# A change to a kernel

A Trainium2 kernel in raw Bass. Each change is traced through the code before it is run; then its result is given, and at the end why.

## The inputs

From the reference program:

~~~python
kernel_name = 'mk_conv_seq_d4_conv_nhwc96_r2_2deded'
~~~

The reference program's inputs, by name, type and shape:

~~~text
x: float32 [8, 64, 64, 48]
L0_conv_w_qkv: float32 [48, 144]
L0_conv_b_qkv: float32 [144]
L0_conv_w_ln: float32 [48, 48]
L0_conv_b_ln: float32 [48]
L0_conv_bn_gamma: float32 [48]
L0_conv_bn_beta: float32 [48]
L0_conv_bn_mean: float32 [48]
L0_conv_bn_var: float32 [48]
L0_conv_w1: float32 [1, 1, 96, 96]
L0_conv_b1: float32 [96]
L0_conv_w2: float32 [3, 3, 96, 96]
L0_conv_b2: float32 [96]
L0_conv_w3: float32 [1, 1, 96, 48]
L0_conv_b3: float32 [48]
L1_conv_dw_kernel: float32 [3, 3, 1, 48]
L1_conv_dw_bias: float32 [48]
L1_conv_pw_kernel: float32 [1, 1, 48, 48]
L1_conv_pw_bias: float32 [48]
L1_conv_gamma: float32 [48]
L1_conv_beta: float32 [48]
L1_conv_moving_mean: float32 [48]
L1_conv_moving_var: float32 [48]
L2_conv_Wr: float32 [48, 4]
L2_conv_br: float32 [4]
L2_conv_Wpw: float32 [4, 48, 192]
L2_conv_bpw: float32 [4, 192]
L2_conv_Wdw: float32 [4, 3, 3, 192]
L2_conv_bdw: float32 [4, 192]
L2_conv_Wpwl: float32 [4, 192, 48]
L2_conv_bpwl: float32 [4, 48]
L2_conv_g1: float32 [192]
L2_conv_b1: float32 [192]
L2_conv_m1: float32 [192]
L2_conv_v1: float32 [192]
L2_conv_g2: float32 [192]
L2_conv_b2: float32 [192]
L2_conv_m2: float32 [192]
L2_conv_v2: float32 [192]
L2_conv_g3: float32 [48]
L2_conv_b3: float32 [48]
L2_conv_m3: float32 [48]
L2_conv_v3: float32 [48]
L3_conv_dw_kernel: float32 [3, 3, 1, 48]
L3_conv_dw_bias: float32 [48]
L3_conv_pw_kernel: float32 [1, 1, 48, 48]
L3_conv_pw_bias: float32 [48]
L3_conv_gamma: float32 [48]
L3_conv_beta: float32 [48]
L3_conv_moving_mean: float32 [48]
L3_conv_moving_var: float32 [48]
~~~

## The kernel

This version passes the check below. Parts that the changes do not touch are left out, as marked.

~~~python
from contextlib import ExitStack
import concourse.bass as bass
from concourse import mybir
F32 = mybir.dt.float32
F32R = mybir.dt.float32r
ALU = mybir.AluOpType
ACT = mybir.ActivationFunctionType
AX = mybir.AxisListType
IMAGES, H, W, C = 8, 64, 64, 48
C2 = 2 * C
TOKENS = H * W
PAIRS = H // 2
HALF = TOKENS // 2
WQ = 4
RUN = W // WQ
EXPERTS = 4
M = 192
M1 = 128
M2 = M - M1
TAPS = 9
WP = W + 2
BANK = 512
CHUNKS = TOKENS // BANK
PCHUNKS = HALF // BANK
ROWS = BANK // W
Q_AT, X_AT, K_AT, TOK = 0, C, 2 * C, 3 * C + 1
SUMS = 2 * C + 1
BN_EPS = 1e-3
SLOPE = 0.2
T_VAR, T_GAMMA, T_MEAN, T_BETA = 0, 4, 8, 12
L0, L1, L3, L2 = 0, 1, 2, 3
T_BLN, T_B3, T_B2, T_DWB1, T_PWB1, T_DWB3, T_PWB3 = 16, 17, 18, 19, 20, 21, 22
T_S1, T_S3, T_BPWL = 23, 35, 47
T_ROWS = 51
U_VAR, U_GAMMA, U_MEAN, U_BETA, U_BPW, U_BDW, U_WDW = 0, 2, 4, 6, 8, 12, 16
U_ROWS = U_WDW + EXPERTS * TAPS
Y_DW, Y_DWB, Y_B1, Y_B3 = 0, 2 * TAPS, 2 * TAPS + 2, 2 * TAPS + 4
Y_ALL = Y_B3 + 1
E_BOTTOM, E_OTHER, E_ALL = M1, M1 + M2, M1 + 3 * M2
# ... lines 40 to 43 left out
    def bank(self, k):
        return self.banks[k % 2]
    def take(self, pe, image, k):
        sem, each, nth = self.readers[k - 2]
        if k >= 2:
            pe.wait_ge(sem, image * each + nth)
        elif not isinstance(image, int) or image > 0:
            pe.wait_ge(sem, image * each)
        return self.banks[k % 2]
# ... lines 53 to 56 left out
        self.engine, self.image, self.k = engine, image, 0
# ... lines 58 to 63 left out
def columns(ap, offset, dims):
    return bass.AP(ap.tensor, ap.offset + offset, [list(ap.ap[0])] + [list(d) for d in dims])
# ... lines 66 to 68 left out
def conv_chain_kernel(nc, a, out):
    ctx = ExitStack()
    with ctx:
# ... lines 72 to 79 left out
        col96 = sb("col96", [C2, T_ROWS])
# ... lines 81 to 86 left out
        inv96, shift96 = sb("inv96", [C2, 4]), sb("shift96", [C2, 4])
# ... lines 88 to 99 left out
        w2_h, w2_l = sb("w2_h", [C2, TAPS, C2], F32R), sb("w2_l", [C2, TAPS, C2], F32R)
        w3eo = sb("w3eo", [C2, 2, C2])
        b2s = sb("b2s", [C2, 1])
# ... lines 103 to 115 left out
        prod, dyn = sb("prod", [128, Y_ALL, EXPERTS]), sb("dyn", [128, Y_ALL])
        wk, ew = sb("wk", [C2, E_ALL]), sb("ew", [C2, 2, E_ALL])
# ... lines 118 to 120 left out
        xcm = sb("xcm", [C2 + 1, RUN * 128])
        xq = sb("xq", [C2 + 1, 2, BANK])
        y1 = sb("y1", [C2, 2, BANK])
        y1_h, y1_l = sb("y1_h", [C2, H + 2, WP], F32R), sb("y1_l", [C2, H + 2, WP], F32R)
        y2 = [t[0:C2, :, :].rearrange("p a n -> p (a n)") for t in (xq, y1)]
        v = sb("v", [C2, 2, BANK])
        a_h = {n: sb(f"a_h{n}", [C2, PAIRS + 2, WP], F32R) for n in (L1, L3)}
        a_l = {n: sb(f"a_l{n}", [C2, PAIRS + 2, WP], F32R) for n in (L1, L3)}
        b_h, b_l = y1_h[:, 1:PAIRS + 1, :], y1_l[:, 1:PAIRS + 1, :]
        x2 = sb("x2", [C2, HALF])
# ... lines 131 to 142 left out
        banks = [ctx.enter_context(nc.psum_tensor(f"bank{n}", [128, BANK], F32)) for n in range(8)]
# ... lines 144 to 147 left out
        conv1_done, conv2_done, w3_done, l1_done = (sem(n) for n in ("conv1_done", "conv2_done", "w3_done", "l1_done"))
        rw_done, expand_done, project_done, l3_done, outt_done = (sem(n) for n in ("rw_done", "expand_done", "project_done", "l3_done", "outt_done"))
# ... lines 150 to 153 left out
        xq_ready, y1_slope, y1_max, y1h_ready, y1l_ready = (sem(n) for n in ("xq_ready", "y1_slope", "y1_max", "y1h_ready", "y1l_ready"))
        y2_slope, y2_ready, v_ready, ah1_ready, al1_ready = (sem(n) for n in ("y2_slope", "y2_ready", "v_ready", "ah1_ready", "al1_ready"))
        b1_copied, b3_copied = sem("b1_copied"), sem("b3_copied")
        x2_ready, mean_ready, rwz_ready, rw_ready = (sem(n) for n in ("x2_ready", "mean_ready", "rwz_ready", "rw_ready"))
        h1_ready, tap1_ready, h2_ready = (sem(n) for n in ("h1_ready", "tap1_ready", "h2_ready"))
        v3_affine, v3_ready, ah3_ready, al3_ready = (sem(n) for n in ("v3_affine", "v3_ready", "ah3_ready", "al3_ready"))
        sync_waits = sem("sync_waits")
        outc_ready, ot_ready, stored = sem("outc_ready"), sem("ot_ready"), sem("stored")
# ... lines 162 to 171 left out
        B_W3, B_L1, B_RW, B_HALO, B_E = 0, 4, 8, 9, 10
        ring_b = Ring(banks[2:4], [(v_ready, PCHUNKS, n + 1) for n in range(PCHUNKS)]
                      + [(x2_ready, PCHUNKS, n + 1) for n in range(PCHUNKS)]
                      + [(rwz_ready, 1, 1), (h1_ready, 14, 2)]
                      + [(h1_ready, 14, n + 3) for n in range(12)])
        C_1, C_2 = 0, 8
        ring_c = Ring(banks[4:6], [(y1_max, CHUNKS, n + 1) for n in range(CHUNKS)]
                      + [(y2_ready, CHUNKS, n + 1) for n in range(CHUNKS)])
        D_P, D_L3, D_OUT = 0, 4, 8
        ring_d = Ring(banks[6:8], [(v3_affine, PCHUNKS, n + 1) for n in range(PCHUNKS)]
                      + [(outc_ready, PCHUNKS, n + 1) for n in range(PCHUNKS)]
                      + [(ot_ready, 4, n + 1) for n in range(4)])
        UNIT_ROWS = 2 * ROWS
# ... lines 185 to 191 stand in the diff
                return h1b, dwb[:, r0:r0 + UNIT_ROWS, :], 1, r0
            r0 = (n - OTHER_UNITS) * UNIT_ROWS
            return h1a, dwa[:, r0:r0 + UNIT_ROWS, :], 0, r0
        def tap_input(n, t):
            src, _, _, r0 = unit(n)
            return src[:, r0 + t // 3:r0 + t // 3 + UNIT_ROWS, t % 3:t % 3 + W]
        def tap_of_step(s):
            pair, rest = divmod(s, 2 * (TAPS - 1))
# ... lines 200 to 209 stand in the diff
        def flat2(name):
            return a[name]
        bn_names = {L0: ("L0_conv_bn_var", "L0_conv_bn_gamma", "L0_conv_bn_mean", "L0_conv_bn_beta"),
                    L1: ("L1_conv_moving_var", "L1_conv_gamma", "L1_conv_moving_mean", "L1_conv_beta"),
                    L3: ("L3_conv_moving_var", "L3_conv_gamma", "L3_conv_moving_mean", "L3_conv_beta"),
                    L2: ("L2_conv_v3", "L2_conv_g3", "L2_conv_m3", "L2_conv_b3")}
        def both(r0, rows, src):
            load(tab96[r0:r0 + rows, :].rearrange("r (a c) -> r a c", a=2), twice(src))
# ... lines 218 to 243 left out
        for r0, rows, src in ((U_BPW, EXPERTS, a["L2_conv_bpw"]), (U_BDW, EXPERTS, a["L2_conv_bdw"]),
                              (U_WDW, EXPERTS * TAPS, a["L2_conv_Wdw"].rearrange("e h w m -> (e h w) m"))):
# ... lines 246 to 249 left out
        for par in range(2):
# ... lines 251 to 270 left out
        def y1_tokens(k):
            return columns(y1[:, :, :], (k % 2) * BANK, [[WQ, PAIRS], [1, WQ], [128, 4]])
        def y1_view(tile, k):
            par, i0 = k // 4, 4 * (k % 4)
            return columns(tile[:, :, :], (1 + par) * WP + 1 + i0, [[2 * WP, PAIRS], [RUN, WQ], [1, 4]])
        def tokens(at, outer=()):
            return columns(tok[:, :, :, :], at, [*outer, [TOK, 2 * RUN], [1, C]])
        def token(par, i, at, n):
            return tok[:, par, i, at:at + n]
        def after(engine, semaphore, value):
            if not isinstance(value, int) or value > 0:
# ... lines 282 to 289 stand in the diff
            for n, tile in enumerate(cleared_tiles):
                nc.vector.memset(tile[:], 0.0).then_inc(cleared, 1)
            steps = [0]
            def step(instruction, name=None):
# ... lines 294 to 296 left out
                if name is not None:
# ... lines 298 to 311 left out
            for tile in (y1_h, y1_l, a_h[L1], a_l[L1], a_h[L3], a_l[L3], h1b):
                rows = tile.shape[1]
# ... lines 314 to 388 left out
            def norms_end(image):
# ... lines 390 to 394 left out
                nc.vector.tensor_tensor(q, q, columns(r[:, :, :], 0, [[1, 2 * RUN], [0, C]]), ALU.mult).then_inc(q_scaled, 1)
# ... lines 396 to 409 left out
            def depthwise(image, s0, s1):
                for s in range(s0, s1):
                    n, t = tap_of_step(s)
                    _, dst, c, _ = unit(n)
                    if t == 1:
                        dve.wait_ge(tap1_ready, UNITS * image + n + 1)
                    else:
                        dve.wait_ge(tap_step, TAP_STEPS * image + s - 1)
                    at = Y_DW + c * TAPS + t
                    nc.vector.scalar_tensor_tensor(out=dst, in0=tap_input(n, t), scalar=dyn[:, at:at + 1],
                                                   in1=dst, op0=ALU.mult, op1=ALU.add).then_inc(tap_step, 1)
            def conv1_out(image, f):
                after(dve, l3_done, PCHUNKS * (image - 1))
                for k in range(CHUNKS):
                    dve.wait_ge(y1_slope, CHUNKS * image + k + 1)
# ... lines 425 to 468 stand in the diff
                dve.wait_ge(mean_sum, f + 1)
                nc.vector.tensor_scalar(mean_b[:, :], ones[0:C2, :], mean[:, 0:1], 1.0 / TOKENS, ALU.mult, ALU.mult)\
                    .then_inc(mean_ready, 1)
            def route(f):
                dve.wait_ge(rw_done, f + 1)
                nc.vector.tensor_tensor(rwz[:, :], ring_b.bank(B_RW)[:, 0:EXPERTS], br[:, :], ALU.add).then_inc(rwz_ready, 1)
            def mix(chain, dst, src):
                chain(nc.vector.tensor_scalar(dst, src[:, 0, :], rw[0:dst.shape[0], 0:1], None, ALU.mult))
                for e in range(1, EXPERTS):
                    chain(nc.vector.scalar_tensor_tensor(out=dst, in0=src[:, e, :], scalar=rw[0:dst.shape[0], e:e + 1],
                                                         in1=dst, op0=ALU.mult, op1=ALU.add))
            def mix_weights(f):
# ... lines 481 to 486 left out
                nc.vector.tensor_scalar(ew[:, 0, :], wk[:, :], mask_par[:, 0:1], None, ALU.mult)
                weight_chain(nc.vector.tensor_scalar(ew[:, 1, :], wk[:, :], mask_par[:, 1:2], None, ALU.mult))
# ... lines 489 to 494 left out
                for half in range(2):
                    nc.vector.tensor_scalar(pc[:, 1 + half, C:C2], pk[:, 1, :], mask_half[:, half:half + 1], None, ALU.mult)\
                        .then_inc(pc_ready, 1)
# ... lines 498 to 518 stand in the diff
            conv1_weights(0)
            conv1_out(0, None)
            iteration(0, 1, None)
# ... lines 522 to 528 stand in the diff
                sp.sem_inc(sync_waits, 1)
        def load_x(sp, image, transposed_images, projected_images):
            src = a["x"][image].rearrange("(j b) (q i) c -> b q j i c", b=2, q=WQ)
            wait(sp, project_done, PCHUNKS * projected_images)
            by_column = xa.rearrange("p (i b c) -> p b i c", b=2, c=C)
            for n in range(2 * WQ):
                par, q = n % 2, n // 2
                sp.dma_start(by_column[q::WQ, par], src[par, q]).then_inc(xa_loaded, 16)
            wait(sp, xqt_done, CHUNKS * transposed_images)
            for n in range(2 * WQ):
                par, q = n % 2, n // 2
                sp.dma_start(tok[q::WQ, par, :, X_AT:X_AT + C], src[par, q]).then_inc(x_loaded, 16)
        def copy_beside(sp, n, copied):
            for hi_or_lo in ((b_h, a_h[n]), (b_l, a_l[n])):
                dst, src = (t[:, :, :].bitcast(F32) for t in hi_or_lo)
                sp.dma_start(dst[0:C, :, :], src[0:C, 2:PAIRS + 2, :]).then_inc(copied, 16)
                sp.dma_start(dst[C:C2, :, :], src[C:C2, 0:PAIRS, :]).then_inc(copied, 16)
        def store(sp, image):
            wait(sp, ot_ready, 4 * image + 4)
            dst = out[image].rearrange("(j b) (q i) c -> q j b (i c)", b=2, q=WQ)
            for q in range(WQ):
                sp.dma_start(dst[q], ot[q::WQ, :].rearrange("p (b n) -> p b n", b=2)).then_inc(stored, 16)
        def beside_l1(sp, f):
            wait(sp, ah1_ready, PCHUNKS * f + PCHUNKS)
            wait(sp, al1_ready, PCHUNKS * f + PCHUNKS)
            wait(sp, conv2_done, CHUNKS * f + CHUNKS)
            wait(sp, l3_done, PCHUNKS * (f - 1))
            copy_beside(sp, L1, b1_copied)
        def beside_l3(sp, b, l1_images):
            wait(sp, ah3_ready, PCHUNKS * b + PCHUNKS)
            wait(sp, al3_ready, PCHUNKS * b + PCHUNKS)
            wait(sp, l1_done, PCHUNKS * l1_images)
            copy_beside(sp, L3, b3_copied)
        @block.sync
        def _(sp):
            load_x(sp, 0, 0, 0)
            for dst, src in loads[0:6]:
                sp.dma_start(dst, src).then_inc(loaded, 16)
            sp.wait_ge(cleared, len(cleared_tiles))
            for dst, src in loads[6::2]:
                sp.dma_start(dst, src).then_inc(loaded, 16)
            sp.wait_ge(prep_dve, marks["placed"])
            for dst, src in placements:
                sp.dma_start(dst, src).then_inc(prep_dma, 16)
# ... lines 573 to 585 left out
            sp.wait_ge(stored, 16 * WQ * IMAGES)
        @block.gpsimd
        def _(pool):
# ... lines 589 to 595 left out
            def scale_k(image):
# ... lines 597 to 599 left out
                nc.gpsimd.tensor_tensor(k, k, columns(u[:, :, :], 2 * RUN, [[1, 2 * RUN], [0, C]]), ALU.mult).then_inc(k_scaled, 1)
            def split_y1(image):
                for k in range(CHUNKS):
                    pool.wait_ge(y1h_ready, CHUNKS * image + k + 1)
                    nc.gpsimd.tensor_tensor(y1_view(y1_l, k), y1_tokens(k), y1_view(y1_h, k).bitcast(F32),
                                            ALU.subtract).then_inc(y1l_ready, 1)
# ... lines 606 to 611 left out
        def _(pe):
# ... lines 613 to 627 left out
            for n, (layer, t) in enumerate(((L1, T_DWB1), (L3, T_DWB3))):
                nc.tensor.matmul(banks[7][0:C2, n:n + 1], pw[layer][0:C, :, :].rearrange("p a c -> p (a c)"), col96[0:C, t:t + 1], start=True, stop=True).then_inc(prep_pe, 1)
            pe.wait_ge(prep_dve, marks["all"])
            pe.wait_ge(prep_dma, 16 * len(placements))
            def attention_scores(image):
                pe.wait_ge(xa_loaded, 32 * WQ * (image + 1))
                for n in range(4):
                    bank = ring_a.take(pe, image, A_XT + n)
                    for m in range(4):
                        i = 4 * n + m
                        last = nc.tensor.transpose(bank[0:C2, m * 128:(m + 1) * 128],
                                                   xa[:, i * C2:(i + 1) * C2], ident[:, :])
                    last.then_inc(xt_done, 1)
                for n in range(8):
# ... lines 642 to 644 left out
                    for m in range(2):
                        i = 2 * n + m
                        last = nc.tensor.matmul(bank[:, m * 2 * C2:(m + 1) * 2 * C2], xcm[:, i * 128:(i + 1) * 128],
                                                qkw[:, :], start=True, stop=True)
                    last.then_inc(qk_done, 1)
            def attention_sums(image):
                bank = ring_a.take(pe, image, A_G)
                pe.wait_ge(x_loaded, 32 * WQ * (image + 1))
                pe.wait_ge(k_scaled, image + 1)
                for par in range(2):
                    for i in range(RUN):
                        first, final = par == 0 and i == 0, par == 1 and i == RUN - 1
                        last = nc.tensor.matmul(bank[0:SUMS, 0:C], token(par, i, X_AT, SUMS), token(par, i, K_AT, C),
                                                start=first, stop=final)
                last.then_inc(g_done, 1)
            def attention_weights(image):
                bank = ring_a.take(pe, image, A_M2)
                pe.wait_ge(gt_ready, 2 * image + 2)
# ... lines 663 to 670 stand in the diff
                        bank = ring_a.take(pe, image, A_XQ + k)
                        for m in range(4):
                            last = nc.tensor.transpose(bank[0:C2, m * 128:(m + 1) * 128],
                                                       token(par, i0 + m, Q_AT, C2), ident[:, :])
                        last.then_inc(xqt_done, 1)
                    if image is not None and k > 0:
                        if k == 1:
                            pe.wait_ge(w1_ready, image + 1)
                        bank = ring_c.take(pe, image, C_1 + k - 1)
# ... lines 680 to 711 stand in the diff
                        if beside == 1 and m == 0:
                            pe.wait_ge(copied, 64 * (image + 1))
                        hi, lo = ((a_h[layer], a_l[layer]), (b_h, b_l))[beside]
                        r0 = m * ROWS + 1 - beside
                        for kw in range(3):
                            for wgt, src in ((wt_h, hi), (wt_l, hi), (wt_h, lo)):
                                last = nc.tensor.matmul(bank[0:C2, :], wgt[layer][:, kw, beside, :],
                                                        src[:, r0:r0 + ROWS, kw:kw + W], start=n == 0, stop=n == 17)
                                n += 1
                    last.then_inc(done, 1)
            def routing(image):
# ... lines 723 to 751 stand in the diff
                    pe.wait_ge(h2_ready, UNITS * image + OTHER_UNITS + m + 1)
                    first = dwa[:, :, :].rearrange("p (j b) w -> p j b w", b=2)[:, m * ROWS:(m + 1) * ROWS]
                    m2 = m % 2
                    other = dwb[:, :, :].rearrange("p (j b) w -> p j b w", b=2)[:, m2 * ROWS:(m2 + 1) * ROWS]
                    for par in range(2):
                        cols = slice(C - C * par, 3 * C - C * par)
                        nc.tensor.matmul(bank[0:C2, :], pc[:, 0, cols], first[:, :, par, :], start=par == 0, stop=False)
                        last = nc.tensor.matmul(bank[0:C2, :], pc[:, 1 + m // 2, cols], other[:, :, par, :],
                                                start=False, stop=par == 1)
                    last.then_inc(project_done, 1)
            def out_tokens(image):
                for n in range(4):
                    bank = ring_d.take(pe, image, D_OUT + n)
                    if n == 0:
                        pe.wait_ge(outc_ready, PCHUNKS * image + PCHUNKS)
                    for m in range(4):
# ... lines 768 to 790 stand in the diff
            attention_weights(0)
            conv1(0, None)
            iteration(0, 1, None)
# ... lines 794 to 801 stand in the diff
            act.wait_ge(cleared, len(cleared_tiles))
            for dst, src in loads[7::2]:
                act.dma_start(dst, src).then_inc(loaded, 16)
            act.wait_ge(prep_dve, marks["variances"])
            nc.scalar.activation(inv96[:, :], inv96[:, :], ACT.Sqrt).then_inc(prep_act, 1)
            nc.scalar.activation(invm[:, :, :], invm[:, :, :], ACT.Sqrt).then_inc(prep_act, 1)
            act.wait_ge(prep_dve, marks["all"])
            def scores_out(image):
                for n in range(4):
                    act.wait_ge(xt_done, 4 * image + n + 1)
                    nc.scalar.activation(xcm[0:C2, n * BANK:(n + 1) * BANK], ring_a.bank(A_XT + n)[0:C2, :], ACT.Copy)\
                        .then_inc(xcm_ready, 1)
                for n in range(8):
                    act.wait_ge(qk_done, 8 * image + n + 1)
                    src = ring_a.bank(A_QK + n)[:, 0:4 * C2].rearrange("p (m b s c) -> p m b s c", m=2, b=2, s=2)
# ... lines 817 to 822 stand in the diff
                act.wait_ge(norm_q, image + 1)
                nc.scalar.activation(s2[:, 0, :], s2[:, 0, :], ACT.Sqrt).then_inc(root_q, 1)
            def root_of_k(image):
# ... lines 826 to 833 stand in the diff
                        nc.scalar.activation(xq[0:C2, k % 2, :], ring_a.bank(A_XQ + k)[0:C2, :], ACT.Copy).then_inc(xq_ready, 1)
                    if image is not None and k > 0:
                        act.wait_ge(conv1_done, CHUNKS * image + k)
# ... lines 837 to 849 stand in the diff
                                     scale=dyn[:, Y_DW + c * TAPS:Y_DW + c * TAPS + 1]).then_inc(tap1_ready, 1)
            def finish_unit(image, n):
                _, dst, _, _ = unit(n)
# ... lines 853 to 895 stand in the diff
                                         accum_out=msum[:, m:m + 1]).then_inc(x2_ready, 1)
# ... lines 897 to 904 stand in the diff
            def tokens_out(b):
                for n in range(4):
                    act.wait_ge(outt_done, 4 * b + n + 1)
# ... lines 908 to 926 stand in the diff
                r0 = 1 + 2 * ROWS * g + par
                act.wait_ge(expand_done, 13 * f + n + 2)
                nc.scalar.activation(dst_tile[:, r0:r0 + 2 * ROWS - 1:2, 1:W + 1],
                                     ring_b.bank(B_E + n)[:, :].rearrange("p (j w) -> p j w", w=W), ACT.Relu,
                                     bias=dyn[:, Y_B1 + c:Y_B1 + c + 1], scale=invm[:, c, 0:1]).then_inc(h1_ready, 1)
# ... lines 932 to 952 stand in the diff
            iteration(0, 1, None)
            with act.Fori(1, IMAGES - 1) as f:
                iteration(f, f + 1, f - 1)
            iteration(IMAGES - 1, None, IMAGES - 2)
            for n in range(UNITS - 2, UNITS):
# ... lines 958 to 965 stand in the diff
    import concourse.bacc as _bacc
    from concourse import mybir as _mybir
# ... lines 968 to 974 left out
    out = nc.dram_tensor("out_dram", (IMAGES, H, W, C), _mybir.dt.float32, kind="ExternalOutput").ap()
    conv_chain_kernel(nc, args, out)
    return _run(nc, [arrays], core_ids=[0]).results[0]["out_dram"]
~~~

## The check

Each version is built for the chip and then run in the instruction-level simulator with its race detector on. The run must end, and the outputs must be finite and agree with the reference within bounds. A version can fail by a data race, a semaphore race, a deadlock, NaN or inf, wrong values, a read of memory that it has not written, or a refusal by the build. The simulator fills memory that was never written with NaN and refuses most reads of bytes that still belong to an earlier tile.

## Change 1, to the kernel above

~~~diff
--- before.py
+++ after.py
@@ -185,7 +185,8 @@
         OTHER_UNITS = PAIRS // UNIT_ROWS
         UNITS = OTHER_UNITS + H // UNIT_ROWS
         TAP_STEPS = UNITS * (TAPS - 1)
-        EXPAND_STEPS, CONV1_STEPS = 8, 1
+        CONV1_STEPS, PROJECT_STEPS = CHUNKS, CHUNKS
+        CONV2_STEPS = TAP_STEPS - CONV1_STEPS - PROJECT_STEPS
         def unit(n):
             if n < OTHER_UNITS:
                 r0 = n * UNIT_ROWS
@@ -200,10 +201,10 @@
             return 2 * pair + rest % 2, 1 + rest // 2
         def last_step(n):
             return 2 * (TAPS - 1) * (n // 2) + 2 * (TAPS - 2) + n % 2 + 1
+        def conv1_steps(k):
+            return CONV1_STEPS * k // CHUNKS, CONV1_STEPS * (k + 1) // CHUNKS
         def conv2_steps(k):
-            first = EXPAND_STEPS + CONV1_STEPS * CHUNKS
-            left = TAP_STEPS - first
-            return first + left * k // CHUNKS, first + left * (k + 1) // CHUNKS
+            return CONV1_STEPS + CONV2_STEPS * k // CHUNKS, CONV1_STEPS + CONV2_STEPS * (k + 1) // CHUNKS
         loads = []
         def load(dst, src):
             loads.append((dst, src))
@@ -282,8 +283,8 @@
                 engine.wait_ge(semaphore, value)
         marks = {}
         H1_WRITES = 14
-        def expand_beside(k):
-            return {0: (), CHUNKS - 1: (), CHUNKS: (CHUNKS - 2, CHUNKS - 1)}.get(k, (k - 1,))
+        BEFORE = -1
+        expand_beside = {BEFORE: (0, 1), 0: (2,), 1: (3, 4), 7: (), 8: (10, 11), **{k: (k + 3,) for k in range(2, 7)}}
         block = ctx.enter_context(nc.Block())
         @block.vector
         def _(dve):
@@ -425,44 +426,42 @@
                     bank = ring_c.bank(C_1 + k)
                     nc.vector.tensor_tensor(y1[:, k % 2, :], bank[0:C2, :], y1[:, k % 2, :], ALU.max).then_inc(y1_max, 1)
                     if f is not None:
-                        s = EXPAND_STEPS + CONV1_STEPS * k
-                        depthwise(f, s, s + CONV1_STEPS)
+                        depthwise(f, *conv1_steps(k))
                     dve.wait_ge(y1_max, CHUNKS * image + k + 1)
                     nc.vector.tensor_copy(y1_view(y1_h, k), y1_tokens(k)).then_inc(y1h_ready, 1)
             def conv2_out(f, back):
-                for k in range(CHUNKS + 1):
-                    if k < CHUNKS:
-                        if back is not None:
-                            depthwise(back, *conv2_steps(k))
-                        dve.wait_ge(y2_slope, CHUNKS * f + k + 1)
-                        dst = y2[(k // 2) % 2][:, (k % 2) * BANK:(k % 2 + 1) * BANK]
-                        nc.vector.scalar_tensor_tensor(out=dst, in0=ring_c.bank(C_2 + k)[0:C2, :],
-                                                       scalar=col96[:, T_B2:T_B2 + 1], in1=dst,
-                                                       op0=ALU.add, op1=ALU.max).then_inc(y2_ready, 1)
-                    m = k // 2 - 1
+                for k in range(CHUNKS):
+                    if back is not None:
+                        depthwise(back, *conv2_steps(k))
+                    dve.wait_ge(y2_slope, CHUNKS * f + k + 1)
+                    dst = y2[(k // 2) % 2][:, (k % 2) * BANK:(k % 2 + 1) * BANK]
+                    nc.vector.scalar_tensor_tensor(out=dst, in0=ring_c.bank(C_2 + k)[0:C2, :],
+                                                   scalar=col96[:, T_B2:T_B2 + 1], in1=dst,
+                                                   op0=ALU.add, op1=ALU.max).then_inc(y2_ready, 1)
                     if k >= 2 and k % 2 == 0:
-                        dve.wait_ge(w3_done, PCHUNKS * f + m + 1)
-                        if m >= 2:
-                            dve.wait_ge(ah1_ready, PCHUNKS * f + m - 1)
-                        x_in = columns(xcm[0:C2, :], m * ROWS * WQ, [[1, ROWS * WQ], [128, RUN]])
-                        nc.vector.scalar_tensor_tensor(
-                            out=v[:, m % 2, :].rearrange("p (a b) -> p a b", b=RUN),
-                            in0=ring_b.bank(B_W3 + m)[0:C2, :].rearrange("p (a b) -> p a b", b=RUN),
-                            scalar=col96[:, T_B3:T_B3 + 1], in1=x_in, op0=ALU.add, op1=ALU.add).then_inc(v_ready, 1)
-                        dve.wait_ge(ah1_ready, PCHUNKS * f + m + 1)
-                        low_part(a_h[L1], a_l[L1], v, m).then_inc(al1_ready, 1)
+                        w3_out(f, k // 2 - 1)
+            def w3_out(f, m):
+                dve.wait_ge(w3_done, PCHUNKS * f + m + 1)
+                if m >= 2:
+                    dve.wait_ge(ah1_ready, PCHUNKS * f + m - 1)
+                x_in = columns(xcm[0:C2, :], m * ROWS * WQ, [[1, ROWS * WQ], [128, RUN]])
+                nc.vector.scalar_tensor_tensor(
+                    out=v[:, m % 2, :].rearrange("p (a b) -> p a b", b=RUN),
+                    in0=ring_b.bank(B_W3 + m)[0:C2, :].rearrange("p (a b) -> p a b", b=RUN),
+                    scalar=col96[:, T_B3:T_B3 + 1], in1=x_in, op0=ALU.add, op1=ALU.add).then_inc(v_ready, 1)
+                dve.wait_ge(ah1_ready, PCHUNKS * f + m + 1)
+                low_part(a_h[L1], a_l[L1], v, m).then_inc(al1_ready, 1)
             def low_part(hi, lo, src, m):
                 rows = slice(m * ROWS + 1, (m + 1) * ROWS + 1)
                 return nc.vector.scalar_tensor_tensor(
                     out=lo[:, rows, 1:W + 1], in0=src[:, m % 2, :].rearrange("p (j w) -> p j w", w=W), scalar=0.0,
                     in1=hi[:, rows, 1:W + 1].bitcast(F32), op0=ALU.max, op1=ALU.subtract)
-            def project_out(b):
-                for m in range(PCHUNKS):
-                    dve.wait_ge(v3_affine, PCHUNKS * b + m + 1)
-                    nc.vector.tensor_tensor(v[:, m % 2, :], v[:, m % 2, :], x2[:, m * BANK:(m + 1) * BANK], ALU.add)\
-                        .then_inc(v3_ready, 1)
-                    dve.wait_ge(ah3_ready, PCHUNKS * b + m + 1)
-                    low_part(a_h[L3], a_l[L3], v, m).then_inc(al3_ready, 1)
+            def project_out(b, m):
+                dve.wait_ge(v3_affine, PCHUNKS * b + m + 1)
+                nc.vector.tensor_tensor(v[:, m % 2, :], v[:, m % 2, :], x2[:, m * BANK:(m + 1) * BANK], ALU.add)\
+                    .then_inc(v3_ready, 1)
+                dve.wait_ge(ah3_ready, PCHUNKS * b + m + 1)
+                low_part(a_h[L3], a_l[L3], v, m).then_inc(al3_ready, 1)
             def mean_out(f):
                 dve.wait_ge(x2_ready, PCHUNKS * f + PCHUNKS)
                 nc.vector.tensor_reduce(mean[:, :], msum[:, :], axis=AX.X, op=ALU.add).then_inc(mean_sum, 1)
@@ -498,21 +497,23 @@
             def iteration(f, attn, back):
                 conv2_out(f, back)
                 if back is not None:
-                    project_out(back)
+                    project_out(back, 0)
+                w3_out(f, PCHUNKS - 1)
+                if back is not None:
+                    project_out(back, 1)
+                    depthwise(back, TAP_STEPS - PROJECT_STEPS, TAP_STEPS)
+                    project_out(back, 2)
+                    project_out(back, 3)
                 mean_out(f)
+                route(f)
                 if attn is not None:
                     norms_begin(attn)
-                route(f)
                 mix_weights(f)
                 if attn is not None:
                     norms_end(attn)
                     sums_out(attn)
                     conv1_weights(attn)
-                depthwise(f, 0, EXPAND_STEPS)
-                if attn is not None:
                     conv1_out(attn, f)
-                else:
-                    depthwise(f, EXPAND_STEPS, TAP_STEPS)
             norms_begin(0)
             norms_end(0)
             sums_out(0)
@@ -522,7 +523,9 @@
             with dve.Fori(1, IMAGES - 1) as f:
                 iteration(f, f + 1, f - 1)
             iteration(IMAGES - 1, None, IMAGES - 2)
-            project_out(IMAGES - 1)
+            depthwise(IMAGES - 1, 0, TAP_STEPS)
+            for m in range(PCHUNKS):
+                project_out(IMAGES - 1, m)
         def wait(sp, semaphore, value):
             if not isinstance(value, int) or value > 0:
                 sp.wait_ge(semaphore, value)
@@ -663,8 +666,8 @@
                 nc.tensor.matmul(bank[0:C, 0:C2], gt[:, :], wva_aug[:, :], start=True, stop=True)
                 nc.tensor.matmul(bank[0:C, C2:C2 + 1], gm[:, :], ones[0:SUMS, 0:1], start=True, stop=True).then_inc(m2_done, 1)
             def conv1(image, f):
-                for k in range(CHUNKS + 1):
-                    if image is not None and k < CHUNKS:
+                for k in range(BEFORE, CHUNKS + 1):
+                    if image is not None and 0 <= k < CHUNKS:
                         if k == 0:
                             pe.wait_ge(q_scaled, image + 1)
                         par, i0 = k // 4, 4 * (k % 4)
@@ -680,32 +683,31 @@
                         pe.wait_ge(xq_ready, CHUNKS * image + k)
                         nc.tensor.matmul(bank[0:C2, :], w1_cur[:, :], xq[:, (k - 1) % 2, :], start=True, stop=True)\
                             .then_inc(conv1_done, 1)
-                    for n in expand_beside(k) if f is not None else ():
-                        expand_first(f, n)
+                    for n in expand_beside[k] if f is not None else ():
+                        expand(f, n)
             def conv2(image):
-                for k in range(CHUNKS + 1):
-                    if k < CHUNKS:
-                        bank = ring_c.take(pe, image, C_2 + k)
-                        for n, (wgt, src, ready) in enumerate(((w2_h, y1_h, y1h_ready), (w2_l, y1_h, y1h_ready),
-                                                               (w2_h, y1_l, y1l_ready))):
-                            if k == 0 and n != 1:
-                                pe.wait_ge(ready, CHUNKS * image + CHUNKS)
-                            for t in range(TAPS):
-                                rows, cols = slice(k * ROWS + t // 3, k * ROWS + t // 3 + ROWS), slice(t % 3, t % 3 + W)
-                                last = nc.tensor.matmul(bank[0:C2, :], wgt[:, t, :], src[:, rows, cols],
-                                                        start=t + n == 0, stop=t == TAPS - 1 and n == 2)
-                        last.then_inc(conv2_done, 1)
+                for k in range(CHUNKS):
+                    bank = ring_c.take(pe, image, C_2 + k)
+                    for n, (wgt, src, ready) in enumerate(((w2_h, y1_h, y1h_ready), (w2_l, y1_h, y1h_ready),
+                                                           (w2_h, y1_l, y1l_ready))):
+                        if k == 0 and n != 1:
+                            pe.wait_ge(ready, CHUNKS * image + CHUNKS)
+                        for t in range(TAPS):
+                            rows, cols = slice(k * ROWS + t // 3, k * ROWS + t // 3 + ROWS), slice(t % 3, t % 3 + W)
+                            last = nc.tensor.matmul(bank[0:C2, :], wgt[:, t, :], src[:, rows, cols],
+                                                    start=t + n == 0, stop=t == TAPS - 1 and n == 2)
+                    last.then_inc(conv2_done, 1)
                     if k >= 2 and k % 2 == 0:
-                        m = k // 2 - 1
-                        bank = ring_b.take(pe, image, B_W3 + m)
-                        pe.wait_ge(y2_ready, CHUNKS * image + 2 * m + 2)
-                        rows = y2[m % 2].rearrange("p (j b w) -> p j b w", b=2, w=W)
-                        for par in range(2):
-                            last = nc.tensor.matmul(bank[0:C2, :], w3eo[:, par, :], rows[:, :, par, :],
-                                                    start=par == 0, stop=par == 1)
-                        last.then_inc(w3_done, 1)
-            def pair_conv(image, layer, ring, first, copied, done):
-                for m in range(PCHUNKS):
+                        w3(image, k // 2 - 1)
+            def w3(image, m):
+                bank = ring_b.take(pe, image, B_W3 + m)
+                pe.wait_ge(y2_ready, CHUNKS * image + 2 * m + 2)
+                rows = y2[m % 2].rearrange("p (j b w) -> p j b w", b=2, w=W)
+                for par in range(2):
+                    last = nc.tensor.matmul(bank[0:C2, :], w3eo[:, par, :], rows[:, :, par, :], start=par == 0, stop=par == 1)
+                last.then_inc(w3_done, 1)
+            def pair_conv(image, layer, ring, first, copied, done, chunks):
+                for m in chunks:
                     bank = ring.take(pe, image, first + m)
                     n = 0
                     for beside in range(2):
@@ -723,29 +725,24 @@
                 bank = ring_b.take(pe, image, B_RW)
                 pe.wait_ge(mean_ready, image + 1)
                 nc.tensor.matmul(bank[:, 0:EXPERTS], mean_b[:, :], wr[:, :], start=True, stop=True).then_inc(rw_done, 1)
-            def expand_other(image):
+            def expand_halo(image):
                 pe.wait_ge(weight_chain.sem, weight_chain.each * (image + 1))
                 x2_rows = x2[:, :].rearrange("p (j w) -> p j w", w=W)
                 bank = ring_b.take(pe, image, B_HALO)
                 nc.tensor.matmul(bank[:, 0:W], ew[:, 0, E_OTHER:E_OTHER + M1], x2_rows[:, PAIRS // 2, :], start=True, stop=True)
                 nc.tensor.matmul(bank[:, W:2 * W], ew[:, 1, E_BOTTOM:E_BOTTOM + M1], x2_rows[:, PAIRS // 2 - 1, :],
                                  start=True, stop=True).then_inc(expand_done, 1)
-                for n in range(4):
-                    par, g = n % 2, n // 2
-                    bank = ring_b.take(pe, image, B_E + n)
-                    nc.tensor.matmul(bank[:, :], ew[:, par, E_OTHER:E_OTHER + M1], x2_rows[:, g * ROWS:(g + 1) * ROWS, :],
-                                     start=True, stop=False)
-                    g += 2
-                    nc.tensor.matmul(bank[:, :], ew[:, par, E_BOTTOM:E_BOTTOM + M1], x2_rows[:, g * ROWS:(g + 1) * ROWS, :],
-                                     start=False, stop=True).then_inc(expand_done, 1)
-            def expand_first(image, n):
+            def expand(image, n):
                 x2_rows = x2[:, :].rearrange("p (j w) -> p j w", w=W)
-                par, g = n % 2, n // 2
-                bank = ring_b.take(pe, image, B_E + 4 + n)
-                nc.tensor.matmul(bank[:, :], ew[:, par, 0:M1], x2_rows[:, g * ROWS:(g + 1) * ROWS, :],
-                                 start=True, stop=True).then_inc(expand_done, 1)
-            def project(image):
-                for m in range(PCHUNKS):
+                bank = ring_b.take(pe, image, B_E + n)
+                par, g = n % 2, (n if n < 4 else n - 4) // 2
+                parts = (((E_OTHER, g), (E_BOTTOM, g + 2)) if n < 4 else ((0, g),))
+                for part, (at, g) in enumerate(parts):
+                    last = nc.tensor.matmul(bank[:, :], ew[:, par, at:at + M1], x2_rows[:, g * ROWS:(g + 1) * ROWS, :],
+                                            start=part == 0, stop=part == len(parts) - 1)
+                last.then_inc(expand_done, 1)
+            def project(image, chunks):
+                for m in chunks:
                     bank = ring_d.take(pe, image, D_P + m)
                     if m == 0:
                         pe.wait_ge(pc_ready, 3 * image + 3)
@@ -768,23 +765,33 @@
                         i = 4 * n + m
                         last = nc.tensor.transpose(bank[:, m * C2:(m + 1) * C2], outc[:, i::RUN], ident[0:C2, 0:C2])
                     last.then_inc(outt_done, 1)
+            def l1(image, chunks):
+                pair_conv(image, L1, ring_b, B_L1, b1_copied, l1_done, chunks)
+            def l3(image):
+                pair_conv(image, L3, ring_d, D_L3, b3_copied, l3_done, range(PCHUNKS))
             def iteration(f, attn, back):
                 conv2(f)
                 if back is not None:
-                    project(back)
-                pair_conv(f, L1, ring_b, B_L1, b1_copied, l1_done)
+                    project(back, (0,))
+                w3(f, PCHUNKS - 1)
+                if back is not None:
+                    project(back, (1,))
+                l1(f, (0, 1))
+                if back is not None:
+                    project(back, (2, 3))
+                l1(f, (2, 3))
                 if attn is not None:
                     attention_scores(attn)
                 routing(f)
                 if back is not None:
-                    pair_conv(back, L3, ring_d, D_L3, b3_copied, l3_done)
+                    l3(back)
                 if attn is not None:
                     attention_sums(attn)
                 if back is not None:
                     out_tokens(back)
                 if attn is not None:
                     attention_weights(attn)
-                expand_other(f)
+                expand_halo(f)
                 conv1(attn, f)
             attention_scores(0)
             attention_sums(0)
@@ -794,8 +801,8 @@
             with pe.Fori(1, IMAGES - 1) as f:
                 iteration(f, f + 1, f - 1)
             iteration(IMAGES - 1, None, IMAGES - 2)
-            project(IMAGES - 1)
-            pair_conv(IMAGES - 1, L3, ring_d, D_L3, b3_copied, l3_done)
+            project(IMAGES - 1, range(PCHUNKS))
+            l3(IMAGES - 1)
             out_tokens(IMAGES - 1)
         @block.scalar
         def _(act):
@@ -817,6 +824,7 @@
                     for s, at in enumerate((Q_AT, K_AT)):
                         dst = columns(tok[:, :, :, :], 2 * n * TOK + at, [[TOK, 2], [RUN * TOK, 2], [1, C]])
                         nc.scalar.activation(dst, src[:, :, :, s, :], ACT.Square).then_inc(squared, 1)
+            def fourth_powers(image):
                 act.wait_ge(squared, 16 * image + 16)
                 nc.scalar.activation(q4.rearrange("p (n c) -> p n c", c=C), tokens(Q_AT), ACT.Square).then_inc(q4_ready, 1)
             def root_of_q(image):
@@ -826,8 +834,9 @@
                 act.wait_ge(norm_k, image + 1)
                 nc.scalar.activation(rk[:, :], rk[:, :], ACT.Sqrt, scale=float(TOKENS)).then_inc(root_k, 1)
             def conv1_slope(image, f):
-                for k in range(CHUNKS + 1):
-                    if image is not None and k < CHUNKS:
+                begun = {2: (0, 1), CHUNKS: (2, 3)}
+                for k in range(BEFORE, CHUNKS + 1):
+                    if image is not None and 0 <= k < CHUNKS:
                         act.wait_ge(xqt_done, CHUNKS * image + k + 1)
                         if k >= 2:
                             act.wait_ge(conv1_done, CHUNKS * image + k - 1)
@@ -837,13 +846,16 @@
                         after(act, y1l_ready, CHUNKS * image + k - 2)
                         nc.scalar.activation(y1[:, (k - 1) % 2, :], ring_c.bank(C_1 + k - 1)[0:C2, :], ACT.Copy, scale=SLOPE)\
                             .then_inc(y1_slope, 1)
-                    for n in expand_beside(k) if f is not None else ():
-                        h1_rows(f, 4 + n)
-                if f is not None:
-                    for n in range(OTHER_UNITS, OTHER_UNITS + 2):
-                        first_tap(f, n)
+                    if f is not None:
+                        for n in expand_beside[k]:
+                            h1_rows(f, n)
+                        for n in begun.get(k, ()):
+                            first_tap(f, n)
             def first_tap(image, n):
                 _, dst, c, _ = unit(n)
+                if n == 0:
+                    after(act, stored, 16 * WQ * image)
+                    act.wait_ge(h1_ready, H1_WRITES * image + 6)
                 if n == OTHER_UNITS:
                     act.wait_ge(h1_ready, H1_WRITES * image + H1_WRITES)
                 nc.scalar.activation(dst, tap_input(n, 0), ACT.Identity, bias=dyn[:, Y_DWB + c:Y_DWB + c + 1],
@@ -853,43 +865,39 @@
                 act.wait_ge(tap_step, TAP_STEPS * image + last_step(n))
                 nc.scalar.activation(dst, dst, ACT.Relu).then_inc(h2_ready, 1)
             def conv2_slope(f, back):
-                finished = {0: (0, 1), 4: (2, 3), 7: (4, 5)}
-                begun = {1: (4,), 2: (5,)}
-                for k in range(CHUNKS + 1):
-                    if back is not None and k == 0:
-                        for n in finished[0]:
-                            finish_unit(back, n)
-                    if k < CHUNKS:
-                        act.wait_ge(conv2_done, CHUNKS * f + k + 1)
-                        after(act, w3_done, PCHUNKS * f + k // 2 - 1)
-                        nc.scalar.activation(y2[(k // 2) % 2][:, (k % 2) * BANK:(k % 2 + 1) * BANK],
-                                             ring_c.bank(C_2 + k)[0:C2, :], ACT.Identity, bias=b2s[:, 0:1], scale=SLOPE)\
-                            .then_inc(y2_slope, 1)
+                finished = {2: (0, 1), 6: (2, 3)}
+                begun = {3: (4,), 4: (5,)}
+                for k in range(CHUNKS):
+                    act.wait_ge(conv2_done, CHUNKS * f + k + 1)
+                    after(act, w3_done, PCHUNKS * f + k // 2 - 1)
+                    nc.scalar.activation(y2[(k // 2) % 2][:, (k % 2) * BANK:(k % 2 + 1) * BANK],
+                                         ring_c.bank(C_2 + k)[0:C2, :], ACT.Identity, bias=b2s[:, 0:1], scale=SLOPE)\
+                        .then_inc(y2_slope, 1)
                     if back is not None:
                         for n in begun.get(k, ()):
                             first_tap(back, n)
-                        for n in finished.get(k, ()) if k > 0 else ():
+                        for n in finished.get(k, ()):
                             finish_unit(back, n)
                     if k >= 2 and k % 2 == 0:
-                        m = k // 2 - 1
-                        act.wait_ge(v_ready, PCHUNKS * f + m + 1)
-                        high_part(a_h[L1], v, m).then_inc(ah1_ready, 1)
+                        l1_high_part(f, k // 2 - 1)
+            def l1_high_part(f, m):
+                act.wait_ge(v_ready, PCHUNKS * f + m + 1)
+                high_part(a_h[L1], v, m).then_inc(ah1_ready, 1)
             def high_part(hi, src, m):
                 return nc.scalar.activation(hi[:, m * ROWS + 1:(m + 1) * ROWS + 1, 1:W + 1],
                                             src[:, m % 2, :].rearrange("p (j w) -> p j w", w=W), ACT.Relu)
-            def project_affine(b, l1_images):
-                for m in range(PCHUNKS):
-                    act.wait_ge(project_done, PCHUNKS * b + m + 1)
-                    if m < 2:
-                        act.wait_ge(al1_ready, PCHUNKS * l1_images + m - 1)
-                    else:
-                        act.wait_ge(al3_ready, PCHUNKS * b + m - 1)
-                    nc.scalar.activation(v[:, m % 2, :], ring_d.bank(D_P + m)[0:C2, :], ACT.Identity,
-                                         bias=dyn[0:C2, Y_B3:Y_B3 + 1], scale=inv96[:, L2:L2 + 1]).then_inc(v3_affine, 1)
-                    act.wait_ge(v3_ready, PCHUNKS * b + m + 1)
-                    high_part(a_h[L3], v, m).then_inc(ah3_ready, 1)
-            def l1_out(f):
-                for m in range(PCHUNKS):
+            def project_affine(b, l1_images, m):
+                act.wait_ge(project_done, PCHUNKS * b + m + 1)
+                if m < 2:
+                    act.wait_ge(al1_ready, PCHUNKS * l1_images + m - 1)
+                else:
+                    act.wait_ge(al3_ready, PCHUNKS * b + m - 1)
+                nc.scalar.activation(v[:, m % 2, :], ring_d.bank(D_P + m)[0:C2, :], ACT.Identity,
+                                     bias=dyn[0:C2, Y_B3:Y_B3 + 1], scale=inv96[:, L2:L2 + 1]).then_inc(v3_affine, 1)
+                act.wait_ge(v3_ready, PCHUNKS * b + m + 1)
+                high_part(a_h[L3], v, m).then_inc(ah3_ready, 1)
+            def l1_out(f, chunks):
+                for m in chunks:
                     act.wait_ge(l1_done, PCHUNKS * f + m + 1)
                     nc.scalar.activation(x2[:, m * BANK:(m + 1) * BANK], ring_b.bank(B_L1 + m)[0:C2, :], ACT.Identity,
                                          bias=conv_bias[:, 0:1], scale=inv96[:, L1:L1 + 1],
@@ -897,8 +905,8 @@
             def route(f):
                 act.wait_ge(rwz_ready, f + 1)
                 nc.scalar.activation(rw[:, :], rwz[:, :], ACT.Sigmoid).then_inc(rw_ready, 1)
-            def l3_out(b):
-                for m in range(PCHUNKS):
+            def l3_out(b, chunks):
+                for m in chunks:
                     act.wait_ge(l3_done, PCHUNKS * b + m + 1)
                     nc.scalar.activation(outc[:, m * BANK:(m + 1) * BANK], ring_d.bank(D_L3 + m)[0:C2, :], ACT.Identity,
                                          bias=conv_bias[:, 1:2], scale=inv96[:, L3:L3 + 1]).then_inc(outc_ready, 1)
@@ -908,19 +916,13 @@
                     src = ring_d.bank(D_OUT + n)[:, 0:4 * C2].rearrange("p (i b c) -> p b i c", b=2, c=C)
                     dst = columns(ot, 4 * n * C, [[RUN * C, 2], [C, 4], [1, C]])
                     nc.scalar.activation(dst, src, ACT.Copy).then_inc(ot_ready, 1)
-            def expand_out(f):
+            def halo_out(f):
                 act.wait_ge(weight_chain.sem, weight_chain.each * (f + 1))
                 bank = ring_b.bank(B_HALO)
                 act.wait_ge(expand_done, 13 * f + 1)
                 for n, (half, r) in enumerate(((slice(0, M2), PAIRS + 1), (slice(M2, M1), 0))):
                     nc.scalar.activation(h1b[half, r, 1:W + 1], bank[half, n * W:(n + 1) * W], ACT.Relu,
                                          bias=dyn[half, Y_B1 + 1:Y_B1 + 2], scale=invm[half, 1, 0:1]).then_inc(h1_ready, 1)
-                for n in range(4):
-                    h1_rows(f, n)
-                after(act, stored, 16 * WQ * f)
-                act.wait_ge(h1_ready, H1_WRITES * f + 6)
-                for n in range(OTHER_UNITS):
-                    first_tap(f, n)
             def h1_rows(f, n):
                 c, dst_tile = (1, h1b) if n < 4 else (0, h1a)
                 par, g = n % 2, (n if n < 4 else n - 4) // 2
@@ -932,21 +934,35 @@
             def iteration(f, attn, back):
                 conv2_slope(f, back)
                 if back is not None:
-                    project_affine(back, f + 1)
-                l1_out(f)
+                    project_affine(back, f + 1, 0)
+                l1_high_part(f, PCHUNKS - 1)
+                if back is not None:
+                    project_affine(back, f + 1, 1)
+                l1_out(f, (0, 1))
+                if back is not None:
+                    finish_unit(back, 4)
+                    finish_unit(back, 5)
+                    project_affine(back, f + 1, 2)
+                    project_affine(back, f + 1, 3)
+                l1_out(f, (2, 3))
                 if attn is not None:
                     scores_out(attn)
                 route(f)
                 if attn is not None:
+                    fourth_powers(attn)
+                if back is not None:
+                    l3_out(back, (0, 1))
+                if attn is not None:
                     root_of_q(attn)
                 if back is not None:
-                    l3_out(back)
+                    l3_out(back, (2, 3))
                     tokens_out(back)
                 if attn is not None:
                     root_of_k(attn)
-                expand_out(f)
+                halo_out(f)
                 conv1_slope(attn, f)
             scores_out(0)
+            fourth_powers(0)
             root_of_q(0)
             root_of_k(0)
             conv1_slope(0, None)
@@ -958,8 +974,9 @@
                 first_tap(IMAGES - 1, n)
             for n in range(UNITS):
                 finish_unit(IMAGES - 1, n)
-            project_affine(IMAGES - 1, IMAGES)
-            l3_out(IMAGES - 1)
+            for m in range(PCHUNKS):
+                project_affine(IMAGES - 1, IMAGES, m)
+            l3_out(IMAGES - 1, range(PCHUNKS))
             tokens_out(IMAGES - 1)
 def kernel(**inputs):
     import numpy as _np
~~~

### Trace

1. Hunks in order.
 - Constants: CONV1_STEPS = PROJECT_STEPS = 8, CONV2_STEPS = 32; new `conv1_steps`, changed `conv2_steps`.
 - `expand_beside` becomes a dict over k = -1..8 for all twelve expand units.
 - DVE: `conv1_out` uses `conv1_steps`; `w3_out(f, 3)` leaves the conv2 loop; `project_out` is per chunk (v, x2, a_h/a_l[L3]); `iteration` interleaves these, and `route` precedes `norms_begin`. The tail runs all 48 steps of the last image.
 - PE: `expand_halo`, `expand` (ring_b, banks 2-3); `w3(f, 3)` after `project(back, (0,))`; L1 and project split into chunks (ring_b, ring_d).
 - ACT: `fourth_powers` split off; `first_tap` placed at k = 2 and 8, then at conv2 k = 3 and 4; `finish_unit` at k = 2 and 6 and after `l1_out(f, (0, 1))`; `project_affine`, `l1_out`, `l3_out` by chunk.

2. Step counts. PAIRS = 32 and UNIT_ROWS = 16 give OTHER_UNITS 2, UNITS 6, TAP_STEPS 48. `conv1_steps(k)` is k..k+1, ending at 8. `conv2_steps`: k=0 8..12, k=3 20..24, k=7 36..40. Then 40..48. Each step runs once, in order, so `tap_step` keeps the meaning its waits assume. The last image takes 0..48 in the tail.

3. Ring B order. Per image PE takes W3 0,1,2,3, L1 0-3, RW, HALO, E 0-11: k = 0..21, still ascending, so `readers[k - 2]` names the previous user of that bank. E0 waits `rwz_ready`; E1 waits `h1_ready` 14f+2; E2 waits 14f+3, from rows 0; E11 waits 14f+12, from rows 9. `expand_beside` gives (0,1), 2, (3,4), 5,6,7,8,9, none, (10,11), which is 0..11. ACT uses the same table, so `expand_done` 13f+n+2 matches halo plus n+1 expands. Counts close.

4. `expand` operands. For n < 4: E_OTHER at g, then E_BOTTOM at g+2, start only on the first and stop on the last. For n >= 4: column 0, one matmul. Same contents as the removed functions. The `weight_chain` wait stays in `expand_halo`, which precedes E0 on PE. `h1_rows` gets n directly and already chooses tile and group by n < 4.

5. Can DVE and ACT lock in conv1? DVE at k=0 issues `y1_max`, then step 0 waits `tap1_ready` 6f+1. ACT supplies that at k=2. Before it, ACT k=2 needs conv1_done 1 and 2, and `after(y1l_ready, 8i+0)`. PE k=2 makes conv1 chunk 1, needing xq_ready 2 (ACT k=1); neither ring_c bank of chunks 0 and 1 needs this image's y1_max. `first_tap(0)` needs h1_ready 14f+6: two halo writes and rows 0-3, rows 3 issued at k=1. The y1l_ready 1 that DVE holds back is first needed at ACT k=3, after the tap. Middle trip: DVE k=4 runs step 4 (unit 0, tap 3), waiting only `tap_step`. No cycle.

6. Units 2 and 3: first tap at k=8 after rows 10, 11, with h1_ready 14f+14 waited. DVE first needs unit 2 at step 16, in conv2 k=2 of the next iteration. Units 4, 5: tap at ACT k=3, 4; DVE step 32 comes at k=6. ACT does not wait for y2_ready of k=6 before those taps. Finishes: units 0, 1 at ACT k=2 need tap_step 15, 16, which DVE reaches in k=1; units 2, 3 at k=6 need 31, 32, reached in k=5. Units 4, 5 need 47, 48, which DVE runs after `project_out(back, 1)`. All precede their waiters.

7. v slots. Does `project_affine(back, f+1, 0)` overwrite slot 0 while L1 chunk 2 is read? It waits al1_ready 4(f+1)-1 = 4f+3, the low part of m=2, which DVE issues only after it waited ah1_ready 4f+3, the high part of m=2. `w3_out(f, 3)` writes slot 1 after ah1_ready 4f+2, the last ACT read there. `project_affine(…, 1)` waits al1_ready 4f+4. Chunks 2, 3 wait al3_ready 4b+1, 4b+2. Interleaving slot 0 and slot 1 thus stays apart.

8. x2 is the sharp place: `project_out(back, m)` adds the previous image's x2 while `l1_out(f, (0, 1))` overwrites it. ACT reaches `l1_out(f, (0, 1))` only after `project_affine(…, 1)` waited v3_ready 4b+2, so DVE has read chunks 0, 1. `l1_out(f, (2, 3))` follows the waits for v3_ready 4b+3 and 4b+4. The order holds.

9. PE/ACT/DVE cycle in the project phase. PE: project 0 (h2_ready 6b+3 from unit 2), w3 3, project 1 (unit 3), L1 0-1, project 2-3. ACT: affine 0, high 3, affine 1, l1_out 0-1, finish 4-5, affine 2-3, l1_out 2-3. DVE: project_out 0, w3_out 3, project_out 1, steps 40-48, project_out 2-3. L1 beside==1 waits `copied`, which needs ah1 and al1 4f+4: both produced before ACT stalls on l1_done. L1 m=2 takes its bank on x2_ready 4f+1, from l1_out 0. No cycle among the three.

10. L1's unguarded beside==0 reads: m=0 takes on v_ready 4f+3, after DVE has waited ah1 and issued al1 of chunk 0; m=1 takes on 4f+4. For m=2 and 3 the earlier `copied` wait already covers all four chunks. The split changes nothing here.

11. Does SP add a cycle? `load_x` waits project_done, and project 2-3 now follow L1 0-1, which needs SP's `copy_beside`. If `load_x` stood ahead of `beside_l1` with the back image counted, that would lock. The SP loop body is left out; the printed lines do not show that order. This remains the open exposure.

12. `route` before `norms_begin` on DVE: rw_done follows `attention_scores`, whose printed bank consumers are ACT's Copy and Square. `fourth_powers` follows ACT `route`, which needs only DVE `route`. `root_of_q` now follows `l3_out(0, 1)`, whose PE work needs copies and v3_affine, already produced. Whether `norms_begin` reads ring_a is in lines left out.

13. xcm: `w3_out(f, 3)` reads it; `scores_out(attn)` rewrites it on ACT after v_ready 4f+4 was waited in `l1_high_part`. dyn: `mix_weights(f)` rewrites it behind rw_ready, which ACT gives after taps and affines of back. y2 slot 1 read by w3 3 ends before conv1 rewrites it, since v_ready 4f+4 follows w3_done.

14. Ends. f=0, back None: DVE, PE and ACT all go straight to chunk 3 and L1. Last iteration, attn None: the k = -1..8 loops still expand and tap units 0-3; then ACT taps 4, 5 and finishes 0-5 while DVE runs 0..48. `project_affine(7, 8, 1)` waits al1_ready 32, the total. Both ends terminate.

15. Weighing: every printed dependency closes. The riskiest new access is the overwrite of x2 chunks 0, 1 before project 2-3, closed by `act.wait_ge(v3_ready, PCHUNKS * b + m + 1)`. The residual risk is a deadlock through the SP order left out. The forecast is a pass.

Verdict before the run: it passes the check (chance of passing: 77 in 100).

### Result

The version passed the check.

## Why change 1 passed

A near version deadlocked:

~~~text
DeadlockException: Deadlock detected!
simulate(): machine quiescent with 42 timeline(s) still parked — deadlock:
  core 0 I-1256: parked on SemWait { wait: SyncWait { sync_type: semaphore, id: 143, ant_name: Some("ah1_ready"), wait_mode: sem_ge_reg, wait_value: None, wait_reg: Some("SP_tmp_1253") }, receive_overhead_ns: 0 }
  core 0 I-1455: parked on SemWait { wait: SyncWait { sync_type: semaphore, id: 124, ant_name: Some("squared"), wait_mode: sem_ge_reg, wait_value: None, wait_reg: Some("Pool_tmp_1451") }, receive_overhead_ns: 8 }
[cut]
~~~

From that version to this one:

~~~diff
--- before.py
+++ after.py
@@ -866,9 +866,6 @@
                 nc.scalar.activation(dst, dst, ACT.Relu).then_inc(h2_ready, 1)
             def conv2_slope(f, back):
-                finished = {4: (2, 3)}
-                begun = {1: (4,), 2: (5,)}
-                if back is not None:
-                    for n in (0, 1):
-                        finish_unit(back, n)
+                finished = {2: (0, 1), 6: (2, 3)}
+                begun = {3: (4,), 4: (5,)}
                 for k in range(CHUNKS):
                     act.wait_ge(conv2_done, CHUNKS * f + k + 1)
~~~

The tight place is ACT's `finish_unit` inside `conv2_slope`. It waits for `tap_step` at `last_step(n)`: 15 and 16 for units 0 and 1, 31 and 32 for units 2 and 3. The change leaves only steps 0 to 8 to `conv1_out`, so DVE runs 8..12 at conv2 k=0 and 12..16 at k=1. Between them it waits for `y2_slope` 8f+1, which ACT supplies.

`finished = {2: (0, 1), 6: (2, 3)}` keeps this acyclic. ACT has issued three slopes before waiting for 16, and DVE needs one to reach it. By ACT's k=6, DVE can have run steps 28..32 of its k=5.

The near version called `finish_unit` for units 0 and 1 before its loop. ACT then wanted 15 while DVE, stopped at 12, wanted the first slope: a certain cycle in the first iteration with a back image. Its `4: (2, 3)` would lock too (not run, since the first lock is met earlier): DVE's `w3_out(f, 1)` waits `ah1_ready` 4f+2, which ACT issues only after those finishes.

The message names SP parked on `ah1_ready` and Pool on `squared`. Both are likely bystanders starved by ACT; the ACT and DVE entries are not in the printed part. The rule, from the code: an in-order engine must not wait for a count whose producer first needs that engine's later increment.

On a chip. No chip run of this version is shown, and a pass in the simulator leaves that open.

The trace in hindsight. The forecast was right. Step 6 decided it: finishes 0 and 1 need `tap_step` 15 and 16, "which DVE reaches in k=1", and finishes 2 and 3 need 31 and 32, reached in k=5. These are the counts the near version broke. The step did not spell out the return edge, `y2_slope` 8f+1, nor `ah1_ready` 4f+2, which makes k=4 too early for units 2 and 3.



Step 11 rested on the left-out SP loop order; the pass settles that this order does not deadlock in the simulator. Step 12 left open whether `norms_begin` reads ring_a; no failure was reported there.

To carry over. When steps are redistributed between loops of two engines that signal each other, recount for each wait how far the producer gets before it needs an increment that the waiter issues only later.
